# A change to a kernel

A Trainium2 kernel in raw Bass. Each change is traced through the code before it is run; then its result is given, and at the end why.

## The inputs

The reference program's inputs, by name, type and shape:

~~~text
L0_attn_hidden_states: float32 [8, 512, 128]
L0_attn_Wq: float32 [128, 128]
L0_attn_Wk: float32 [128, 128]
L0_attn_Wv: float32 [128, 128]
L0_attn_Wg: float32 [128, 128]
L0_attn_Wo: float32 [128, 128]
L0_attn_lepe_w: float32 [128, 1, 5]
L0_attn_lepe_b: float32 [128]
L0_ffn_shared_gate: float32 [256, 128]
L0_ffn_shared_up: float32 [256, 128]
L0_ffn_shared_down: float32 [128, 256]
L0_ffn_gate_w: float32 [8, 128, 256]
L0_ffn_up_w: float32 [8, 128, 256]
L0_ffn_down_w: float32 [8, 256, 128]
L0_ffn_router_w: float32 [8, 128]
L0_ffn_routing_bias: float32 [8]
~~~

## The kernel

This version passes the check below. Parts that the changes do not touch are left out, as marked.

~~~python
from contextlib import ExitStack
import numpy as np
import concourse.bass as bass
from concourse import mybir
P = 128
ALU = mybir.AluOpType
ACT = mybir.ActivationFunctionType
AX = mybir.AxisListType
F32 = mybir.dt.float32
F32R = mybir.dt.float32r
BF16 = mybir.dt.bfloat16
I32 = mybir.dt.int32
B, S, D = 8, 512, 128
T = S // P
NH, DK = 8, 16
E = 8
I = 256
HALVES = I // P
GU = 2 * I
EW = 2 * GU + I
TAPS = 5
PAD = TAPS // 2
VW = D + 2
EPS = 1e-5
LN_LINKS = 3
ROUTE_LINKS = 15
PLACE_LINKS = 6
NA = 5
GROUPS = (((1,0),(1,1),),((1,2),(1,3),(1,4),),((1,5),(1,6),(1,7),),((3,0),(3,1),),((3,2),(3,3),(3,4),),((3,5),(3,6),),((3,7),),)
NG = len(GROUPS)
XT, XB, HB, YB, GB, YG, ROOMS, POOL = 6, 5, 4, 3, 3, 3, 2, 4
PACE, HOP, NEAR = 160, 14, 10
HOP_PE, ADDRESS = 20, 11
LOADED, COLD = 4, 340
WARM = 20
LETTERS = "".join(chr(c) for c in range(35, 126) if c not in (39, 92))
URGENCY = (
    "WLFWSb^ukX}PPPnPCcJNT;RELRIJR8=6@K?didXL<:VH0&UF>CSFKJaSYsKdP]JRNN5L3reTK/]YP[UOTFBVLWXSmQM{YMeWcIMPVu]/PKNPLU"
    "9cdUP[QP=QOF.mAU[d`PiaT2RtH5OT5J_Q0POWIcIGD]Hg>Sz[ZFMQKMNUHPPT5ZXLyUPNcIDI[MV._?BEbY<]PZcWapWBRI8_P9#KMtOdZL]W"
    ";BMVRPHGw{E9H_`PCRebp=V^TVPMT`TPPJLFCXSP1iJ6h7VOtYFLTOD4iOPMVcQMNTCaE_RpLw@=PSZP]E_>}2HXW4#OS@eSVaVRQ^<Pe2MbQE"
    "[NUPAMARdDJEWGQHHKQ_TB9APPYWRPDPN?R@bPPLDJGTPI=KB8/jBWI@[GPLbGYU@;LWInDWX#P[VWfF=RLI[XQPMC_ECQQKPj=gRX#[CR|aPP"
    "fMPP@QZp[D`PILnKkQA_XJB$WQXYYQXRQTczS:LKR$K_nPHUSI@DUA_ENPL9Z>EhKfzW_c[>HdRJM4WHvHtRM7PGVPZC=Z2DPWP0^<NnPMRH@$"
    "9FOYFYbBbLNTXS;G9U2Y#PZc}CT:>PPMAOQ=dqPPbYMPE@gXYP}SrVCkcFM/OWThI>|PV>PBbITT>l9aOPpUAP,P;LOAQPLC8+S[LQ^P[cA)Ka"
    "REbO)G^5<N)ZbPK0JM=]P#cXT-KVCWPJY<:JAFQTqPY[PR[^^PjVWPOHFPJ;+V?XWJGbS^=PRGEGPLNP]M^@U;KNFyC6[_2CRFDN;YMQSPYh}R"
    "`COluH{IQ[ZB^P9.f^eXLJu>jPPHOUE`TASYPZn#?AdAWPP@;Iv7XEbWRKjL`Z[HQPhabV8CWeo0-bR@OWOSU^T}#qDoiqD`1GMT$PHjHdL>CY"
    "n}%V*YUIWUNKPvDS@]MB]:PPVfWDJPXPRKFB7Z}2cXUSF?WDUsk)JX]OZG@SHaH<EGe]LPPWLW:P0PIsJ=RbIP@J4A=L_MFaP4KU#[CJVIP=Wa"
    "1RII]6OdVPTVf9YJPV@aSEbOnHY1DLKRY_Oc^5lIPEUS2NbRJTY4M+u<SIgD_WIFVPS]MZIJMaK]QE:KaK?YPPS=Q9MLLePU9WKRUJZHKQ`QC8"
    "p@T]-XUL?hO._PP(P[IcUZ^QM@j*JBM;PHUZK5YgP3RMGgPLXM^7F3$HIQYGPP`H?E[QO1Q?O6U[:VP=RHPP[nSUDeQDWCDObHbQN<SO6:VQWI"
    "}=SFXNGF6NGQDJU@POZPH]LT[VMGOWLN#QbNPN]X8PP=LSF[`5UQ.PGMPQ;PPPR>#KDU@9GdLW[]5Y5,:GObLai8]ISOZNCLUS>LQ#Y:BIYJYU"
    "@N_V:A]WkJ<lE`OXPHLd*eYOPK:D:HE>jR@GDSVQ(BSTjE?EJ4kZJKRKHI=W?pIGFLXPHBCFbTbUR=ANPQM[MPYcSPFWFL#KcP[A>8LIqNKC%H"
    "1GTNdUG;,JGQaDFGFfPYSD0RY8]I5=DiG2?EOKVPN<NTTBP<9PULHVQFP7H4LWcZPNL5OSDD1.ZMPOIWeG>N6XAOPNNPa=PLD;TN[>ZLZFE9BQ"
    "W`DOK@EWHLDR[nOKKPJf@>PSNZMCVQJ]5?=SSPM>hC>^ELRW[N[CNB2O`P9.UWKOVUH,URG8PhV*NPO?TaC1:>Y(P;Ud[]C64RPHKYWc@URORH"
    "Pj<Q#P@dTG^:^iLP@SDUBGf<PzPf3PHRPINBKKX3KR?+tPX-PMP$PAAVqPUGLRM(TPNJiCR7Lcb2S7=RO.4.E@F[.J3RJ}J`>.=J#V@f-}4G$G"
    "O[QKDB(fI_).6f1DC4Cs,K+V/VQPKgiHzLW.N(]$PeA4qAD&0HQVQD)/j8QBCTP+UNPGr/K5M:GTn,nPVYS/Z[RHIMKW8QJL$JKSSUHY1cHTgj"
    "SW<[JR1alJOO8QG;?OsL9DBONB1=]h]1UOXjYPY#HDO^bK8O7HOPMM[_CKGF")
BLANK = 2 * T * D
def blocks(g):
    return 2 * T * len(GROUPS[g]) + E - 1
def pairs(g):
    return (blocks(g) + 1) // 2
def width(g, n):
    return min(2, blocks(g) - 2 * n)
def tiles(g):
    return T * len(GROUPS[g])
ROOM = max(blocks(g) for g in range(NG)) * P
LOADS = ([(("x", 0), 256, 1), (("squares",), 128, 1), (("router",), 4, 1), (("x", 1), 256, 1), (("tables",), 52, 1),
          (("shared",), 384, 3), (("x", 2), 256, 1)]
         + [load for n in range(E // 2) for load in ((("w", n), 768, 4), (("x", 3 + n), 256, 1))] + [(("x", 7), 256, 1)]
         + [(("blank", i), ROOM // 2, -(-ROOM // BLANK)) for i in range(2)] + [(("attn",), 320, 5), (("consts",), 640, 9)])
def group_of(l, b):
    return next(g for g, members in enumerate(GROUPS) if (l, b) in members)
class Plan:
    def __init__(self):
        self.ops, self.line = {}, {}
        self.pair, self.first_pair = [], {}
        for g in range(NG):
            self.first_pair[g] = len(self.pair)
            self.pair += [(g, n) for n in range(pairs(g))]
        self.describe()
        self.search()
    UNORDERED = ("front", "silu", "hid", "sdown", "add", "out", "scatter", "gather")
    def op(self, key, engine, length, *needs, lands=0):
        needs = [n for n in needs if n]
        if engine and key[0] not in self.UNORDERED:
            line = key[:2] if len(key) > 2 and key[0] != "tap" else key[:1]
            if line in self.line:
                needs.append(self.line[line])
            self.line[line] = key
        self.ops[key] = (engine, length, needs, lands)
    def describe(self):
        op = self.op
        at, channel = 72, 0
        for key, kb, transfers in LOADS:
            channel = max(channel, at + 150) + kb / (1.3 if key == ("shared",) else 2.8)
            at += 50 * transfers
            op(key, None, 0, lands=max(channel, at + 150) + 40)
        op(("cut_router",), "ACT", 12, ("router",))
        op(("cut_router_lo",), "DVE", 12, ("cut_router",))
        op(("cut_earlier",), "ACT", 30, ("squares",))
        op(("cut_shared",), "ACT", 53, ("shared",))
        op(("cut_shared_lo",), "DVE", 60, ("cut_shared",))
        for e in range(E):
            op(("cut_w", e), "ACT", 53, ("w", e // 2))
            op(("cut_w_lo", e), "DVE", 62, ("cut_w", e))
        op(("cut_attn",), "ACT", 64, ("attn",))
        op(("cut_attn_lo",), "DVE", 70, ("cut_attn",))
        for b in range(B):
            self.norm(1, b, ("x", b))
            self.shared(1, b)
            self.norm(2, b, *(("add", 1, b, s) for s in ("first", "second", "shared")))
            self.attention(b)
            self.norm(3, b, ("attended", b))
            self.shared(3, b)
            op(("out", b), "SP", 47, *(("add", 3, b, s) for s in ("first", "second", "shared")))
        for g in range(NG):
            self.route(g)
            self.experts(g)
        for r, (g, n) in enumerate(self.pair):
            self.routed(r, g, n)
    def norm(self, l, b, *needs):
# ... lines 121 to 125 left out
        free = ()
        if l > 1:
            free = (("turn", l - 1, b),)
        if l == 2:
            g = group_of(1, b)
            free += tuple(("scatter", g, n) for n in range(2 * tiles(g)))
        op(("norm", l, b, 0), "ACT", 80, ("shift", l, b), *free)
        op(("norm", l, b, 1), "ACT", 80, ("norm", l, b, 0))
        op(("turn", l, b), "PE", 290 if (l, b) == (1, 0) else 45, ("norm", l, b, 1), ("squares",), lands=-245 * ((l, b) == (1, 0)))
        op(("hi", l, b), "ACT", 50, ("turn", l, b))
        op(("lo", l, b), "DVE", 60, ("hi", l, b))
        if l != 2:
            op(("logits", l, b), "PE", 90, ("lo", l, b), ("cut_router_lo",))
            op(("bias", l, b), "DVE", 33, ("logits", l, b), ("tables",))
    def shared(self, l, b):
        op = self.op
        for half in range(HALVES):
            u = ("S", l, b, half)
            first = ("logits", l, b) if half == 0 else ("front", ("S", l, b, 0), 0)
            self.unit(u, ("lo", l, b), ("cut_shared_lo",), first)
            self.gated(u)
        op(("sdown", l, b), "PE", 182, ("hid", ("S", l, b, 1)))
        op(("add", l, b, "shared"), "DVE", 60, ("sdown", l, b))
    def unit(self, u, *needs, halves=2):
        if halves == 2:
            self.op(("front", u, 1), "PE", 73, *needs)
            needs = (("front", u, 1),)
        self.op(("front", u, 0), "PE", 73, *needs)
    def gated(self, u):
        self.op(("silu", u), "ACT", 50, ("front", u, 0))
        self.op(("hid", u), "DVE", 60, ("silu", u))
    def route(self, g):
        op = self.op
        logits = [("bias", *member) for member in GROUPS[g]]
        if g >= 2:
            for key in logits:
                e, length, needs, lands = self.ops[key]
                self.ops[key] = (e, length, needs + [("probs", g - 2)], lands)
        op(("clamp", g), "DVE", 32, *logits, ("weigh", g - 1) if g else None)
        op(("sigmoid", g), "ACT", 31, ("clamp", g))
        op(("inverse", g), "DVE", 47, ("clamp", g))
        op(("probs", g), "DVE", 92, ("inverse", g), ("sigmoid", g))
        op(("best", g), "DVE", 116, ("probs", g))
        op(("second", g), "DVE", 142, ("best", g))
        op(("choose", g), "DVE", 13, ("second", g))
        op(("count", g), "PE", 35, ("choose", g), ("cut_earlier",))
        op(("based", g), "DVE", 106, ("count", g), ("table", g - 1) if g else None, ("place", g - 1) if g else None)
        op(("place", g), "DVE", 74, ("based", g))
        op(("table", g), "DVE", 85, ("based", g))
        op(("weigh", g), "DVE", 53, ("second", g))
        free = ()
        if g < ROOMS:
            free = (("blank", g),)
        else:
            other = g - ROOMS
            free = (("pair_turn", self.first_pair[other] + pairs(other) - 1),)
        for n in range(2 * tiles(g)):
            op(("scatter", g, n), "POOL", 126, ("place", g), *free, ("norm", *GROUPS[g][n // 2 // T], 1), lands=200)
            free = (("scatter", g, n),)
    def experts(self, g):
        op = self.op
        done = [("store", self.first_pair[g] + n) for n in range(pairs(g))]
        for l, b in GROUPS[g]:
            for n in range(2 * T):
                op(("gather", l, b, n), "POOL", 126, *done, lands=200)
                done = [("gather", l, b, n)]
            op(("add", l, b, "first"), "DVE", 106, ("gather", l, b, 2 * T - 1), ("weigh", g))
            op(("add", l, b, "second"), "DVE", 106, ("add", l, b, "first"))
    def routed(self, r, g, n):
        op, u = self.op, ("R", r)
        def back(name, steps, *more):
            return (name, r - steps, *more) if r >= steps else None
        scattered = [("scatter", g, m) for m in range(2 * tiles(g))] if n == 0 else [("load", r - 1)]
        op(("load", r), "SP", 47, *scattered, back("pair_turn", XB), lands=190)
        if n % LOADED == 0:
            op(("regs", r), "PE", 40, ("table", g), ("front", ("R", r - 1), 0) if r >= 1 else None)
        op(("pair_turn", r), "PE", 25, ("load", r), ("squares",), ("front", ("R", r - 2), 0) if r >= 2 else None)
        op(("pair_hi", r), "ACT", 28, ("pair_turn", r), ("front", ("R", r - 2), 0) if r >= 2 else None)
        op(("pair_lo", r), "DVE", 33, ("pair_hi", r))
        cut = [("cut_w_lo", e) for e in range(E)] if r == 0 else [("front", ("R", r - 1), 0)]
        self.unit(u, ("pair_lo", r), ("regs", r - n % LOADED), *cut, halves=width(g, n))
        self.gated(u)
        op(("hidden_turn", r), "PE", 45, ("hid", u), back("hidden_turn", 1), back("down", 2))
        op(("hT_copy", r), "ACT", 48, ("hidden_turn", r), back("down", 2), lands=ADDRESS)
        op(("down", r), "PE", 90, ("hT_copy", r), back("down", 1))
        op(("y_copy", r), "ACT", 28, ("down", r), back("store", YB))
        op(("store", r), "SP", 47, ("y_copy", r), lands=190)
    def attention(self, b):
        op = self.op
        def last(name):
            return (name, b - 1) if b else None
        kv, q, vg = (("A", b, which) for which in ("KV", "Q", "VG"))
        ready = ("cut_attn_lo",), ("consts",)
        self.unit(kv, ("lo", 2, b), *ready, ("front", ("A", b - 1, "VG"), 0) if b else None)
        self.unit(q, ("front", kv, 0))
        self.unit(vg, ("front", q, 0))
        op(("k_tok", b), "ACT", 49, ("front", kv, 0), last("rope_sin"), *(("cut_w_lo", e) for e in range(E)))
        op(("v_tok", b), "ACT", 49, ("front", kv, 0), ("k_tok", b), last("kv"))
        op(("rope_cos", b), "DVE", 62, ("k_tok", b), last("kv"))
        op(("rope_sin", b), "DVE", 75, ("rope_cos", b))
        op(("rope_add", b), "DVE", 72, ("rope_sin", b))
        op(("q_cos", b), "DVE", 60, ("front", q, 0), last("q_add"))
        op(("q_sin", b), "DVE", 60, ("front", q, 0), last("q_add"))
# ... lines 229 to 267 left out
    def stage(self, key):
# ... lines 269 to 274 left out
        elif name in self.BETWEEN:
            return 0
        elif name in ("scatter", *self.ROUTING):
            return key[1]
        elif len(key) >= 3 and key[1] in (1, 2, 3) and name != "tap":
            l, b = key[1:3]
        elif len(key) >= 2:
# ... lines 282 to 305 left out
    def schedule(self, rank):
# ... lines 307 to 313 left out
        yg = [None] * YG
        self.xt_before, self.yg_before = {}, {}
        count = {"silu": 0, "hid": 0}
        free = {e: 0 for e in self.order}
# ... lines 318 to 321 left out
        for key, o in ops.items():
            for n in o[2]:
                users.setdefault(n, []).append(key)
# ... lines 325 to 384 left out
        def settle(key, t):
            name = key[0]
            if name == "front" and (key[2] == 1 or (*key[0:2], 1) not in ops):
                self.units.append(key[1])
                if key[1][0] in "RS":
                    self.hidden.append(key[1])
            if name in count:
                count[name] += 1
            if name == "sdown":
                self.shared_order.append(key[1:3])
# ... lines 395 to 408 left out
            if name == "gather" and key[3] == 0:
                i = min((i for i in range(YG) if not yg[i] or after(yg[i]) is not None),
# ... lines 411 to 417 left out
        while waiting:
            near = {}
            for key in waiting:
# ... lines 421 to 424 left out
                t = max(t, ready_at[key], free[engine])
                if key[0] in ("scatter", "gather"):
                    t = max(t, last_move + PACE)
                near.setdefault(engine, []).append((t, key))
# ... lines 429 to 441 left out
            if engine == "PE":
                if t - free[engine] > COLD and t > 1000:
# ... lines 444 to 446 left out
            free[engine] = end[key]
            if key[0] in ("scatter", "gather"):
                last_move = t
            self.order[engine].append(key)
# ... lines 451 to 453 left out
        t = self.start[key]
        return tuple(sum(1 for u in self.units if self.end.get(("front", u, j), t) + HOP <= t) for j in (1, 0))
def build(nc, x, wq, wqp, wk, wv, wg, wo, lepe_w, lepe_b, sgate, sup, sdown, gate_w, up_w, down_w,
          router, cos_f, sin_f, cos_t, sin_t, blockmask, headmask, tables, squares, out):
    plan = Plan()
    units = plan.units
    nth_unit = {u: n for n, u in enumerate(units)}
    nth_hidden = {u: n for n, u in enumerate(plan.hidden)}
    nth_shared = {lb: n for n, lb in enumerate(plan.shared_order)}
    first_pair = plan.first_pair
    with ExitStack() as ctx:
        def sb(name, shape, dt=F32):
            return ctx.enter_context(nc.sbuf_tensor(name, shape, dt))
        def ps(name, shape=(P, 512)):
            return ctx.enter_context(nc.psum_tensor(name, list(shape), F32))
        def sem(name):
            return ctx.enter_context(nc.semaphore(name))
        gu = [ps(f"gu{i}", (P, 2, 512)) for i in range(2)]
        pool_ps = [ps(f"pool{i}") for i in range(POOL)]
        w = sb("w", [P, E, EW])
        w_flat = w[:].rearrange("p e n -> p (e n)")
        sw_hi, sw_lo = sb("sw_hi", [P, GU], F32R), sb("sw_lo", [P, GU], F32R)
        swd = sb("swd", [P, I])
        raw = sb("raw", [P, E + 1, GU])
        raw_attn = sb("raw_attn", [P, NA * D + E])
        aw_hi, aw_lo = sb("aw_hi", [P, NA * D], F32R), sb("aw_lo", [P, NA * D], F32R)
        router_cut = sb("router_cut", [P, 2, E], F32R)
        QQ, KV, VG = slice(0, 2 * D), slice(2 * D, 4 * D), slice(3 * D, 5 * D)
        wo_sb = sb("wo_sb", [P, D])
        taps, tap_bias = sb("taps", [P, TAPS]), sb("tap_bias", [P, 1])
        cosf, sinf = sb("cosf", [P, S]), sb("sinf", [P, S])
        cost, sint = sb("cost", [P, T, DK]), sb("sint", [P, T, DK])
        bmask, hmask = sb("bmask", [P, D]), sb("hmask", [P, NH])
        NBMAX = ROOM // P
        tables_sb = sb("tables_sb", [P, E + E + NBMAX + E * E])
        rbias_sb, rising_sb = tables_sb[:, 0:E], tables_sb[:, E:2 * E]
        rows_sb = tables_sb[:, 2 * E:2 * E + NBMAX]
        tri_sb = tables_sb[:, 2 * E + NBMAX:].rearrange("p (e j) -> p e j", e=E)
        squares_sb = sb("squares_sb", [P, 2, P])
        ident, earlier_raw = squares_sb[:, 0], squares_sb[:, 1]
        earlier_bf, ones_bf = sb("earlier_bf", [P, P], BF16), sb("ones_bf", [P, P], BF16)
        X = sb("X", [P, B, T, D])
        xn = sb("xn", [P, B, T, D])
        xt_hi = [sb(f"xt_hi{i}", [P, S], F32R) for i in range(XT)]
        xt_lo = [sb(f"xt_lo{i}", [P, S], F32R) for i in range(XT)]
        stats, mv = sb("stats", [P, 4, T, 6]), sb("mv", [P, 4, B, T, 2])
        ve, rstd = sb("ve", [P, 4, B, T]), sb("rstd", [P, 4, B, T])
        shifts = sb("shifts", [P, 4, B, T])
        minus_half = sb("minus_half", [P, T])
        groups = range(NG)
        wsel = [sb(f"wsel{g}", [P, 2, tiles(g)]) for g in groups]
        onehot = [sb(f"onehot{g}", [P, 2, tiles(g), E]) for g in groups]
        chosen = [sb(f"chosen{g}", [P, tiles(g) + 1, E], BF16) for g in groups]
        places = [sb(f"places{g}", [P, 2, tiles(g)], I32) for g in groups]
        offsets = [sb(f"offsets{g}", [P, blocks(g)], I32) for g in groups]
        TMAX = max(tiles(g) for g in groups)
        L_of = [sb(f"L{i}", [P, TMAX, E]) for i in range(2)]
        L = [L_of[g % 2][:, 0:tiles(g)] for g in groups]
        neg, pos = [sb(name, [P, TMAX, E]) for name in ("neg", "pos")]
        pt = sb("pt", [P, 3, TMAX, E])
        pr, found, rest = [sb(name, [P, TMAX, E]) for name in ("pr", "found", "rest")]
        m_top, lead, psum2 = sb("m_top", [P, 2, TMAX]), sb("lead", [P, TMAX]), sb("psum2", [P, TMAX])
        padded, prod, base = sb("padded", [P, E], I32), sb("prod", [P, E, E]), sb("base", [P, E])
        place_f, sel_f = sb("place_f", [P, TMAX, E]), sb("sel_f", [P, 2, TMAX, E])
        spot_f = sb("spot_f", [P, 2, TMAX])
        reached, nexp = sb("reached", [P, NBMAX, E]), sb("nexp", [P, NBMAX])
        xb = [sb(f"xb{i}", [P, 2, D]) for i in range(XB)]
        xbt_hi = [sb(f"xbt_hi{i}", [P, 2 * P], F32R) for i in range(2)]
        xbt_lo = [sb(f"xbt_lo{i}", [P, 2 * P], F32R) for i in range(2)]
        gs = [sb(f"gs{i}", [P, 512]) for i in range(GB)]
        hs = [sb(f"hs{i}", [P, 512]) for i in range(HB)]
        hT = [sb(f"hT{i}", [P, 512]) for i in range(2)]
        ys = [sb(f"ys{i}", [P, 2, D]) for i in range(YB)]
        yg = [sb(f"yg{i}", [P, 2, T, D]) for i in range(YG)]
        k_rot = sb("k_rot", [P, T, D])
        v_tok = sb("v_tok", [P, T, VW])
        vT = [sb(f"vT{i}", [P, S + 2 * PAD]) for i in range(2)]
        vsum = [sb(f"vsum{i}", [P, 1]) for i in range(2)]
        ogate = [sb(f"ogate{i}", [P, S]) for i in range(2)]
        kv_bd, ks_bd = sb("kv_bd", [P, D]), sb("ks_bd", [P, NH])
        den, rden = sb("den", [P, T * NH]), sb("rden", [P, T * NH])
        rden_wide = sb("rden_wide", [P, T * NH, DK])
        conv, att, oT, k_tok, ks_, qc, qs, q_rot, rden_bc = [raw[:, n] for n in range(9)]
        k_tok, ks_ = [ap.rearrange("p (t d) -> p t d", t=T) for ap in (k_tok, ks_)]
        sorted_rows = [nc.dram_tensor(f"x_sorted{i}", [ROOM, D], F32).ap() for i in range(ROOMS)]
        x_sorted = [sorted_rows[g % ROOMS][0:blocks(g) * P] for g in groups]
        y_sorted = [nc.dram_tensor(f"y_sorted{g}", [blocks(g) * P, D], F32).ap() for g in groups]
        x_loaded = [sem(f"x_loaded{b}") for b in range(B)]
        shared_loaded, router_loaded, tables_loaded = sem("shared_loaded"), sem("router_loaded"), sem("tables_loaded")
        w_loaded = [sem(f"w_loaded{n}") for n in range(E // 2)]
        attn_loaded, const_loaded = sem("attn_loaded"), sem("const_loaded")
        squares_loaded = sem("squares_loaded")
        zero_set, blanked = sem("zero_set"), [sem(f"blanked{i}") for i in range(ROOMS)]
        router_hi_done, router_lo_done = sem("router_hi_done"), sem("router_lo_done")
        shared_hi_done, shared_lo_done = sem("shared_hi_done"), sem("shared_lo_done")
        w_hi_done, w_lo_done = sem("w_hi_done"), sem("w_lo_done")
        attn_hi_done, attn_lo_done = sem("attn_hi_done"), sem("attn_lo_done")
        earlier_done, half_set, ones_set, pads_set = sem("earlier_done"), sem("half_set"), sem("ones_set"), sem("pads_set")
        half_ready, gu_ready, silu_done, h_done = sem("half_ready"), sem("gu_ready"), sem("silu_done"), sem("h_done")
        xb_loaded = [sem(f"xb_loaded{i}") for i in range(XB)]
        y_stored = [sem(f"y_stored{i}") for i in range(YB)]
        xbt_ready, xbt_hi_done, xbt_lo_done = sem("xbt_ready"), sem("xbt_hi_done"), sem("xbt_lo_done")
        hT_ready, hT_done, y_ready, y_copied = sem("hT_ready"), sem("hT_done"), sem("y_ready"), sem("y_copied")
        shared_ready, updated = sem("shared_ready"), [sem(f"updated{b}") for b in range(B)]
        ln_link = {l: sem(f"ln_link{l}") for l in (1, 2, 3)}
        rstd_done = {l: sem(f"rstd_done{l}") for l in (1, 2, 3)}
        shift_done = {l: sem(f"shift_done{l}") for l in (1, 2, 3)}
        xn_done = {l: sem(f"xn_done{l}") for l in (1, 2, 3)}
        xnT_ready = {l: sem(f"xnT_ready{l}") for l in (1, 2, 3)}
        xt_hi_done = {l: sem(f"xt_hi_done{l}") for l in (1, 2, 3)}
        xt_lo_done = {l: sem(f"xt_lo_done{l}") for l in (1, 2, 3)}
        logits_ready = {l: sem(f"logits_ready{l}") for l in (1, 3)}
        bias_link = {l: sem(f"bias_link{l}") for l in (1, 3)}
        logits_read = {l: sem(f"logits_read{l}") for l in (1, 3)}
        clamped = sem("clamped")
        sig_done = sem("sig_done")
        route_link = sem("route_link")
        chosen_done = sem("chosen_done")
        weigh_link = sem("weigh_link")
        counts_ready = sem("counts_ready")
        counts_read = sem("counts_read")
        place_link = sem("place_link")
        pick_link = sem("pick_link")
        places_done = sem("places_done")
        offsets_done = sem("offsets_done")
        scattered = [sem(f"scattered{g}") for g in groups]
        gathered = [sem(f"gathered{b}") for b in range(B)]
        q_cos_done, q_sin_done, q_rot_done = sem("q_cos_done"), sem("q_sin_done"), sem("q_rot_done")
        k_copied, k_link, k_rot_done = sem("k_copied"), sem("k_link"), sem("k_rot_done")
        vT_done, v_tok_done, og_done = sem("vT_done"), sem("v_tok_done"), sem("og_done")
        kv_ready, kv_bd_done, den_ready, den_link = sem("kv_ready"), sem("kv_bd_done"), sem("den_ready"), sem("den_link")
        rden_done, widened, rbc_ready, rbc_done = (sem(n) for n in ("rden_done", "widened", "rbc_ready", "rbc_done"))
        conv0_done, conv_link, num_ready, att_done = sem("conv0_done"), sem("conv_link"), sem("num_ready"), sem("att_done")
        o_sum_done, oT_done, proj_ready = sem("o_sum_done"), sem("oT_done"), sem("proj_ready")
        stored = sem("stored")
        def wait(eng, s, value):
            if value > 0:
                eng.wait_ge(s, value)
        class Once:
            def __init__(self, eng):
                self.eng, self.reached = eng, {}
            def wait_ge(self, s, value):
                if value > self.reached.get(s, 0):
                    self.reached[s] = value
                    self.eng.wait_ge(s, value)
        def update(l, b, step):
            if step == "attention":
                return 4
            done = sorted(("first", "second", "shared"), key=lambda s: plan.start["add", l, b, s])
            return (0 if l == 1 else 4) + done.index(step) + 1
        def freed(n):
            u = units[n]
            if u[0] == "R":
                return (h_done, nth_hidden[u] + 1), (h_done, nth_hidden[u] + 1)
            if u[0] == "S":
                return (h_done, nth_hidden[u] + 1), (h_done, nth_hidden[u] + 1)
            b = u[1]
            return {"Q": ((q_cos_done, b + 1), (q_sin_done, b + 1)), "VG": ((vT_done, b + 1), (og_done, b + 1)),
                    "KV": ((v_tok_done, b + 1), (v_tok_done, b + 1))}[u[2]]
        def bank(u):
            return gu[nth_unit[u] % 2]
        def misc(*key):
            return pool_ps[plan.misc[key]]
        def run(engine, stages):
            for name, *key in plan.order[engine]:
                stages[name](*key)
        block = ctx.enter_context(nc.Block())
        aw_raw, router_raw = raw_attn[:, 0:NA * D], raw_attn[:, NA * D:]
        @block.sync
        def _(sp):
            once = Once(sp)
            def load_x(b):
                sp.dma_start(X[:, b], x[b].rearrange("(t p) d -> p t d", p=P)).then_inc(x_loaded[b], 16)
            def load(r):
                g, n = plan.pair[r]
                if n == 0:
                    once.wait_ge(scattered[g], 16 * 2 * tiles(g))
                wait(once, xbt_ready, r - XB + 1)
                k = width(g, n)
                sp.dma_start(xb[r % XB][:, 0:k], x_sorted[g][2 * n * P:(2 * n + k) * P].rearrange(
                    "(j p) d -> p j d", p=P)).then_inc(xb_loaded[r % XB], 16)
            def store(r):
                g, n = plan.pair[r]
                once.wait_ge(y_copied, r + 1)
                k = width(g, n)
                sp.dma_start(y_sorted[g][2 * n * P:(2 * n + k) * P].rearrange("(j p) d -> p j d", p=P),
                             ys[r % YB][:, 0:k]).then_inc(y_stored[r % YB], 16)
            def store_out(b):
                once.wait_ge(updated[b], 7)
                sp.dma_start(out[b].rearrange("(t p) d -> p t d", p=P), X[:, b]).then_inc(stored, 16)
            def blank(i):
                if i == 0:
                    once.wait_ge(zero_set, 1)
                zeros = yg[YG - 1][:].rearrange("p k t d -> p (k t d)")
                rows = sorted_rows[i].rearrange("(p n) d -> p (n d)", p=P)
                for at in range(0, ROOM, BLANK):
                    n = min(BLANK, ROOM - at)
                    sp.dma_start(rows[:, at:at + n], zeros[:, 0:n]).then_inc(blanked[i], 16)
            load_x(0)
            sp.dma_start(squares_sb[:], squares.rearrange("s p n -> p s n")).then_inc(squares_loaded, 16)
            sp.dma_start(router_raw, router).then_inc(router_loaded, 16)
            load_x(1)
            sp.dma_start(tables_sb[:], tables.to_broadcast([P, tables.shape[-1]])).then_inc(tables_loaded, 16)
            sp.dma_start(raw[:, E, 0:I], sgate).then_inc(shared_loaded, 16)
            sp.dma_start(raw[:, E, I:GU], sup).then_inc(shared_loaded, 16)
            sp.dma_start(swd[:].rearrange("p (s d) -> p s d", s=HALVES),
                         sdown.rearrange("(s p) d -> p s d", p=P)).then_inc(shared_loaded, 16)
            load_x(2)
            for n in range(E // 2):
                pair = slice(2 * n, 2 * n + 2)
                sp.dma_start(raw[:, pair, 0:I], gate_w[pair].rearrange("e p n -> p e n")).then_inc(w_loaded[n], 16)
                sp.dma_start(raw[:, pair, I:GU], up_w[pair].rearrange("e p n -> p e n")).then_inc(w_loaded[n], 16)
                for e in range(2 * n, 2 * n + 2):
                    sp.dma_start(w[:, e, 2 * GU:].rearrange("p (s d) -> p s d", s=HALVES),
                                 down_w[e].rearrange("(s p) d -> p s d", p=P)).then_inc(w_loaded[n], 16)
                load_x(3 + n)
            load_x(7)
            blank(0)
            blank(1)
            for o, src in enumerate((wq, wqp, wk, wv, wg)):
                sp.dma_start(aw_raw[:, o * D:(o + 1) * D], src).then_inc(attn_loaded, 16)
            for dst, src in ((wo_sb[:], wo), (taps[:], lepe_w.rearrange("d o k -> d (o k)")),
                             (tap_bias[:], lepe_b.rearrange("(d o) -> d o", o=1)),
                             (cosf[:], cos_f), (sinf[:], sin_f),
                             (cost[:], cos_t.rearrange("(t p) d -> p t d", p=P)),
                             (sint[:], sin_t.rearrange("(t p) d -> p t d", p=P)),
                             (bmask[:], blockmask), (hmask[:], headmask)):
                sp.dma_start(dst, src).then_inc(const_loaded, 16)
            run("SP", {"load": load, "store": store, "out": store_out})
            once.wait_ge(stored, 16 * B)
        @block.tensor
        def _(pe):
            once = Once(pe)
            held = {}
            def take(bank, done, value):
                if bank in held:
                    once.wait_ge(*held[bank])
                held[bank] = (done, value)
            def product3(dst, w_h, w_l, m_h, m_l, start, stop):
                pe.matmul(dst, w_h, m_h, start=start, stop=False)
                pe.matmul(dst, w_l, m_h, start=False, stop=False)
                return pe.matmul(dst, w_h, m_l, start=False, stop=stop)
            expert = {}
            def find_experts(r):
                g, n = plan.pair[r]
                if n == 0:
                    once.wait_ge(offsets_done, g + 1)
                end = min(n + LOADED, pairs(g))
                _, found = nc.values_load_multi_w_load_instructions(
                    offsets[g][0:1, 2 * n:min(2 * end, blocks(g))], engines=[mybir.EngineType.PE],
                    min_val=0, max_val=(E - 1) * EW, skip_runtime_bounds_check_because=(
                        "the first of the E bases is zero, so of E bases 1 to E lie at or under a block's first row"))
                for i in range(end - n):
                    expert[r + i] = found[2 * i:2 * i + 2]
            def pair_turn(r):
                once.wait_ge(xb_loaded[r % XB], 16 * (r // XB + 1))
                m = plan.misc["pair_turn", r]
                take(m, xbt_lo_done, r + 1)
                for j in range(width(*plan.pair[r])):
                    mm = pe.transpose(pool_ps[m][:, j * P:(j + 1) * P], xb[r % XB][:, j], ident)
                mm.then_inc(xbt_ready, 1)
            def front(u, j):
                if nth_unit[u] >= 2:
                    once.wait_ge(*freed(nth_unit[u] - 2)[j])
                dst = bank(u)
                if u[0] == "R":
                    r = u[1]
                    once.wait_ge(xbt_lo_done, r + 1)
# ... lines 722 to 729 left out
                elif u[0] == "S":
# ... lines 731 to 810 left out
            def count(g):
                once.wait_ge(chosen_done, g + 1)
                if g == 0:
                    once.wait_ge(earlier_done, 1)
# ... lines 815 to 869 left out
        def _(act):
            once = Once(act)
            def copy(dst, src, ready, value, done, *free):
                once.wait_ge(ready, value)
                for s, n in free:
# ... lines 875 to 903 left out
            def round_xn(l, b):
                free = ()
                if plan.xt_before[l, b]:
                    free = ((gu_ready, nth_unit[plan.xt_before[l, b]] + 1),)
                copy(xt_hi[plan.xt_of[l, b]][:], misc("turn", l, b)[:], xnT_ready[l], b + 1, xt_hi_done[l], *free)
# ... lines 909 to 938 left out
                wait(once, att_done, b - 1)
                once.wait_ge(pads_set, 1)
                nc.scalar.activation(vT[b % 2][:, PAD:PAD + S], bank(u)[:, 0], ACT.Copy,
                                     accum_out=vsum[b % 2][:]).then_inc(vT_done, 1)
            def out_gate(b):
                u = ("A", b, "VG")
                copy(ogate[b % 2][:], bank(u)[:, 1], gu_ready, nth_unit[u] + 1, og_done, (oT_done, b - 1))
            def first_tap(b):
                once.wait_ge(vT_done, b + 1)
                wait(once, o_sum_done, b)
                if b == 0:
                    once.wait_ge(const_loaded, 144)
                nc.scalar.activation(conv, vT[b % 2][:, 0:S], ACT.Identity, bias=tap_bias[:, 0:1],
                                     scale=taps[:, 0:1]).then_inc(conv0_done, 1)
            def widen(b):
                copy(rden_wide[:], rden[:].rearrange("p (n o) -> p n o", o=1).to_broadcast([P, T * NH, DK]), rden_done,
                     b + 1, widened, (rbc_ready, b))
            def spread_rden(b):
                copy(rden_bc, misc("spread", b)[:], rbc_ready, b + 1, rbc_done, (att_done, b), (shared_lo_done, 1))
            def cut_weights(e):
                once.wait_ge(w_loaded[e // 2], 64)
                nc.scalar.activation(w[:, e, 0:GU].bitcast(F32R), raw[:, e], ACT.Copy).then_inc(w_hi_done, 1)
            def cut_router():
                once.wait_ge(router_loaded, 16)
                nc.scalar.activation(router_cut[:, 0], router_raw, ACT.Copy).then_inc(router_hi_done, 1)
            def cut_shared():
                once.wait_ge(shared_loaded, 48)
                nc.scalar.activation(sw_hi[:], raw[:, E], ACT.Copy).then_inc(shared_hi_done, 1)
            def cut_earlier():
                once.wait_ge(squares_loaded, 16)
                nc.scalar.activation(earlier_bf[:], earlier_raw, ACT.Copy).then_inc(earlier_done, 1)
            def cut_attn():
                once.wait_ge(attn_loaded, 80)
                nc.scalar.activation(aw_hi[:], aw_raw, ACT.Copy).then_inc(attn_hi_done, 1)
            run("ACT", {"cut_router": cut_router, "cut_shared": cut_shared, "cut_earlier": cut_earlier,
                        "cut_w": cut_weights, "cut_attn": cut_attn, "norm": normalize, "hi": round_xn,
                        "sigmoid": sigmoids, "pair_hi": pair_hi, "silu": silu, "hT_copy": hT_copy, "y_copy": y_copy,
                        "k_tok": keys, "v_tok": values, "vT": values_T, "og": out_gate, "conv0": first_tap,
                        "widen": widen, "rden_bc": spread_rden})
        @block.gpsimd
        def _(pool):
            once = Once(pool)
            def root(l, b):
                once.wait_ge(ln_link[l], (b + 1) * LN_LINKS)
                nc.gpsimd.tensor_tensor(rstd[:, l, b], ve[:, l, b], minus_half[:], ALU.pow).then_inc(rstd_done[l], 1)
            def pace(*key):
                half_through, through = plan.through(key)
                wait(once, half_ready, half_through)
                wait(once, gu_ready, through)
            def scatter(g, n):
                t, k = n // 2, n % 2
                l, b = GROUPS[g][t // T]
                once.wait_ge(xn_done[l], b + 1)
                once.wait_ge(places_done, g + 1)
                if n == 0 and g < ROOMS:
                    once.wait_ge(blanked[g], 16 * -(-ROOM // BLANK))
                if n == 0 and g >= ROOMS:
                    once.wait_ge(xbt_ready, first_pair[g - ROOMS] + pairs(g - ROOMS))
                pace("scatter", g, n)
                nc.gpsimd.indirect_dma_start(
                    x_sorted[g], bass.IndirectOffsetOnAxis(places[g][:, k, t:t + 1], 0),
                    xn[:, b, t % T], None).then_inc(scattered[g], 16)
            def gather(l, b, n):
                g = group_of(l, b)
                k, t = n // T, n % T
                slot = plan.yg_of[l, b]
                if n == 0:
                    last = first_pair[g] + pairs(g) - 1
                    for i in range(YB):
                        once.wait_ge(y_stored[i], 16 * ((last - i) // YB + 1))
                    old = plan.yg_before[l, b]
                    if old:
                        once.wait_ge(updated[old[1]], update(*old, "second"))
                    elif slot == YG - 1:
                        for i in range(ROOMS):
                            once.wait_ge(blanked[i], 16 * -(-ROOM // BLANK))
                at = GROUPS[g].index((l, b)) * T + t
                pace("gather", l, b, n)
                nc.gpsimd.indirect_dma_start(
                    yg[slot][:, k, t], None, y_sorted[g],
                    bass.IndirectOffsetOnAxis(places[g][:, k, at:at + 1], 0)).then_inc(gathered[b], 16)
            nc.gpsimd.memset(ones_bf[:], 1.0).then_inc(ones_set, 1)
            nc.gpsimd.memset(minus_half[:], -0.5).then_inc(half_set, 1)
            nc.gpsimd.memset(yg[YG - 1][:], 0.0).then_inc(zero_set, 1)
            nc.gpsimd.memset(vT[0][:], 0.0)
            nc.gpsimd.memset(vT[1][:], 0.0)
            nc.gpsimd.memset(v_tok[:], 1.0).then_inc(pads_set, 1)
            once.wait_ge(half_set, 1)
            run("POOL", {"root": root, "scatter": scatter, "gather": gather})
        @block.vector
        def _(dve):
            once = Once(dve)
            v = nc.vector
            def link(s, n):
                wait(once, s, n)
            def pair_lo(r):
                once.wait_ge(xbt_hi_done, r + 1)
                if r >= 2:
                    once.wait_ge(gu_ready, nth_unit["R", r - 2] + 1)
                n = width(*plan.pair[r]) * P
                v.tensor_tensor(xbt_lo[r % 2][:, 0:n], misc("pair_turn", r)[:, 0:n], xbt_hi[r % 2][:, 0:n].bitcast(F32),
                                ALU.subtract).then_inc(xbt_lo_done, 1)
            def hidden(u):
                n = nth_hidden[u]
                once.wait_ge(silu_done, n + 1)
                if n >= HB:
                    old = plan.hidden[n - HB]
                    if old[0] == "R":
                        once.wait_ge(hT_ready, old[1] + 1)
                    else:
                        once.wait_ge(shared_ready, nth_shared[old[1:3]] + 1)
                if u[0] == "R":
                    k = width(*plan.pair[u[1]])
                    v.tensor_tensor(hs[n % HB][:].rearrange("p (j i) -> p j i", j=2)[:, 0:k],
                                    gs[n % GB][:].rearrange("p (j i) -> p j i", j=2)[:, 0:k], bank(u)[:, 0:k, I:GU],
                                    ALU.mult).then_inc(h_done, 1)
                else:
                    v.tensor_tensor(hs[n % HB][:], gs[n % GB][:], bank(u)[:, 1], ALU.mult).then_inc(h_done, 1)
            def flat(ap):
                return ap.rearrange("p t d -> p (t d)")
            def add(l, b, step):
                if step == "shared":
                    once.wait_ge(shared_ready, nth_shared[l, b] + 1)
                    wait(once, updated[b], update(l, b, "shared") - 1)
                    v.scalar_tensor_tensor(out=flat(X[:, b]), in0=misc("sdown", l, b)[:], scalar=0.5, in1=flat(X[:, b]),
                                           op0=ALU.mult, op1=ALU.add).then_inc(updated[b], 1)
                    return
                g, k = group_of(l, b), ("first", "second").index(step)
                if k == 0:
                    once.wait_ge(gathered[b], 16 * 2 * T * (1 if l == 1 else 2))
                    once.wait_ge(weigh_link, 3 * (g + 1))
                wait(once, updated[b], update(l, b, step) - 1)
                at = GROUPS[g].index((l, b)) * T
                for t in range(T):
                    ins = v.scalar_tensor_tensor(out=X[:, b, t], in0=yg[plan.yg_of[l, b]][:, k, t],
                                                 scalar=wsel[g][:, k, at + t:at + t + 1], in1=X[:, b, t],
                                                 op0=ALU.mult, op1=ALU.add)
                ins.then_inc(updated[b], 1)
# ... lines 1077 to 1309 left out
def shape_constants():
# ... lines 1311 to 1318 left out
    return {
# ... lines 1320 to 1325 left out
        "block_rows": np.arange(ROOM // P, dtype=f) * f(P),
# ... lines 1327 to 1353 left out
~~~

## The check

Each version is built for the chip and then run in the instruction-level simulator with its race detector on. The run must end, and the outputs must be finite and agree with the reference within bounds. A version can fail by a data race, a semaphore race, a deadlock, NaN or inf, wrong values, a read of memory that it has not written, or a refusal by the build. The simulator fills memory that was never written with NaN and refuses most reads of bytes that still belong to an earlier tile.

## Change 1, to the kernel above

~~~diff
--- before.py
+++ after.py
@@ -66,7 +66,7 @@
 LOADS = ([(("x", 0), 256, 1), (("squares",), 128, 1), (("router",), 4, 1), (("x", 1), 256, 1), (("tables",), 52, 1),
           (("shared",), 384, 3), (("x", 2), 256, 1)]
          + [load for n in range(E // 2) for load in ((("w", n), 768, 4), (("x", 3 + n), 256, 1))] + [(("x", 7), 256, 1)]
-         + [(("blank", i), ROOM // 2, -(-ROOM // BLANK)) for i in range(2)] + [(("attn",), 320, 5), (("consts",), 640, 9)])
+         + [(("attn",), 320, 5), (("consts",), 640, 9)])
 def group_of(l, b):
     return next(g for g, members in enumerate(GROUPS) if (l, b) in members)
 class Plan:
@@ -174,9 +174,7 @@
         op(("table", g), "DVE", 85, ("based", g))
         op(("weigh", g), "DVE", 53, ("second", g))
         free = ()
-        if g < ROOMS:
-            free = (("blank", g),)
-        else:
+        if g >= ROOMS:
             other = g - ROOMS
             free = (("pair_turn", self.first_pair[other] + pairs(other) - 1),)
         for n in range(2 * tiles(g)):
@@ -668,8 +666,6 @@
                                  down_w[e].rearrange("(s p) d -> p s d", p=P)).then_inc(w_loaded[n], 16)
                 load_x(3 + n)
             load_x(7)
-            blank(0)
-            blank(1)
             for o, src in enumerate((wq, wqp, wk, wv, wg)):
                 sp.dma_start(aw_raw[:, o * D:(o + 1) * D], src).then_inc(attn_loaded, 16)
             for dst, src in ((wo_sb[:], wo), (taps[:], lepe_w.rearrange("d o k -> d (o k)")),
@@ -990,8 +986,6 @@
                 l, b = GROUPS[g][t // T]
                 once.wait_ge(xn_done[l], b + 1)
                 once.wait_ge(places_done, g + 1)
-                if n == 0 and g < ROOMS:
-                    once.wait_ge(blanked[g], 16 * -(-ROOM // BLANK))
                 if n == 0 and g >= ROOMS:
                     once.wait_ge(xbt_ready, first_pair[g - ROOMS] + pairs(g - ROOMS))
                 pace("scatter", g, n)
@@ -1009,9 +1003,6 @@
                     old = plan.yg_before[l, b]
                     if old:
                         once.wait_ge(updated[old[1]], update(*old, "second"))
-                    elif slot == YG - 1:
-                        for i in range(ROOMS):
-                            once.wait_ge(blanked[i], 16 * -(-ROOM // BLANK))
                 at = GROUPS[g].index((l, b)) * T + t
                 pace("gather", l, b, n)
                 nc.gpsimd.indirect_dma_start(
~~~

### Trace

1. The diff, hunk by hunk.
   - `LOADS`: the two `("blank", i)` entries go, so the plan has no such ops; the modelled times of `attn` and `consts` move earlier.
   - `route`: for g < ROOMS (groups 0 and 1) the first scatter loses its need `("blank", g)`; for g >= 2 the `pair_turn` need stays.
   - sync block: the calls `blank(0)` and `blank(1)` go. They wrote `sorted_rows[0]` and `sorted_rows[1]` (DRAM `x_sorted0/1`) from `yg[YG - 1]` and raised `blanked[i]`.
   - `scatter`: the wait on `blanked[g]` goes.
   - `gather`: the wait on `blanked` for slot YG-1 goes.

2. Do any waits on `blanked` remain without an increment? The printed waits were in `scatter` and `gather`, and both are removed. `def blank(i)` stays but is not called; its `once.wait_ge(zero_set, 1)` goes with it. `run("SP", {...})` maps only load, store and out, and `LOADS` ops have engine None, so no stage lookup for "blank" arises from the printed lines. No deadlock follows here.

3. Does the plan still resolve its names? `op` collects needs as keys; `("blank", g)` was named only in `route` among the printed lines, and that need is gone. `free` starts as `()` and for g < 2 stays `()` at n = 0, then becomes `(("scatter", g, n),)`. This is well formed.

4. What did the blanking provide for DRAM? `sorted_rows[i]` is `nc.dram_tensor(f"x_sorted{i}", [ROOM, D], F32)`, with no input kind, so nothing fills it from the host. Sizes: the largest group has 3 members, so `blocks` = 2*4*3+8-1 = 31 and ROOM = 31*128 = 3968 rows. A two-member group has 2*4*2+7 = 23 blocks, 2944 rows.

5. Which rows do the scatters write? Group 0 is `((1,0),(1,1))`, tiles(0) = 8. Scatter n runs 0..15, each moving 128 rows `xn[:, b, t % T]` to `places[0][:, k, t:t+1]`. That is 16*128 = 2048 rows out of 2944. Places come from per-expert counts padded to whole blocks (`padded`, `base`), the reason for the E-1 = 7 extra blocks. So at least 896 rows are never scattered: expert tails and unused blocks past the last expert. Group 1, three members: 24*128 = 3072 of 3968, again 896 left.

6. Which rows do the loads read? For pair r = 0, (g, n) = (0, 0), k = 2: `x_sorted[0][0:256]` into `xb[0]`. n runs to pairs(0)-1 = 11, where width is min(2, 23-22) = 1: rows 2816..2943. So all 2944 rows are read, unconditionally, the 896 unscattered ones included. Nothing in `load` skips blocks past the used count; `offsets` picks only the expert's weights.

7. Who else could write those rows before the read? `scatter` and the removed `blank` are the only printed writers of `sorted_rows`/`x_sorted`. Lines 815 to 869 are PE and 875 to 938 are ACT; neither is shown writing it, and the printed stage maps of SP and POOL contain no other one. For group 0, room 0 has no earlier user. So the bytes hold the simulator's NaN fill, and the DMA of `load` reads them.

8. Does the read itself fail, or do the NaNs merely travel? The check says memory never written is filled with NaN, while the refusal it states concerns bytes still belonging to an earlier tile. These are named DRAM tensors, not pool tiles, so the load gets NaN in `xb[r % XB]`. Question: can a padding row's NaN stay confined to its row and never be gathered?

9. Follow it. `pair_turn` does `pe.transpose(pool_ps[m][:, j*P:(j+1)*P], xb[r % XB][:, j], ident)`. The Trainium skill's TensorE page describes this as a pass with the data as one operand and identity as the other, `out = in.T @ identity`. Taken as arithmetic, the contraction over the 128 rows would multiply a NaN row by the identity's zeros, and 0*NaN is NaN, so a partial block's genuine rows would be spoiled. If the transpose is a pure move (the PSUM page has transposes writing the input dtype uncast), NaN stays in its own column of the transpose.

10. Take the milder reading further. `xbt_hi`/`xbt_lo` have features on partitions and rows on the free axis. The routed front of lines 722 to 729 is left out, but `hidden` reads `bank(u)[:, 0:k, I:GU]` with gate in the lower part of each 512 columns, so the output has rows on partitions and GU = 512 columns: tokens are the stationary side. A NaN row gives a NaN output partition only. Then `hs` has NaN in that partition, `hidden_turn` transposes `hs` into `hT`, and `down` yields NaN in that row of `ys`. Stored to `y_sorted`, this row is never gathered, as gathers use `places`, which name genuine rows. Under the pure-move reading NaN is confined to rows that no output uses, unless the run checks intermediates for finiteness: the check's outputs must be finite, and an engine result of NaN on the way can be flagged.

11. Reuse of rooms: group 2 takes room 0 with ROOMS = 2 after group 0's last `pair_turn`; its padding rows hold group 0's or 1's finite data, or remaining NaN, rows 2944..3967 (31 blocks against 23) included. The original blanked all ROOM rows, so the blanking served these too. Its stale finite rows were already tolerated, so the values of padding rows did not matter except that they be finite. That fits a purpose of keeping NaN out, not of keeping zeros.

12. The `yg` slot. `memset(yg[YG - 1][:], 0.0)` remains on Pool, raising `zero_set`, now with no waiter. The first gather into slot 2 writes those bytes through a DMA from the Pool queue. Does anything order memset and gather? The GPSIMD page warns that consecutive Pool instructions are no barrier between cores. But `gather` waits at n = 0 on `y_stored` for every slot, many steps later, with no edge from the memset directly. `half_set` at 1 covers the preceding `minus_half` memset, not this one; `pads_set` is raised by a later memset on the same queue and is waited on by ACT before `vT`. A layer-1 gather may precede that, so this ordering is only doubtful, a possible race behind the NaN finding.

13. Weighing. Certain on every schedule: `load` for groups 0 and 1 reads at least 896 unwritten rows each, giving NaN in `xb` and through `pair_turn`, `pair_hi`, `front` and `silu`. That is met at the first expert's partial block, before any gather into slot 2. The forecast is that NaN turns up on the way, with the memset-to-gather race as the lesser possibility.

Verdict before the run: it produces NaN or inf (chance of passing: 6 in 100).

### Result

The version produced NaN or inf.

~~~text
NonfiniteError: x_sorted0 has 7808 nan elements, 23.828125%
~~~

## Why change 1 failed

Another version passed the same check. Against the failing version (the hunks that bear on the fault; 5 others are left out):

~~~diff
--- before.py
+++ after.py
@@ -66,7 +68,7 @@
 LOADS = ([(("x", 0), 256, 1), (("squares",), 128, 1), (("router",), 4, 1), (("x", 1), 256, 1), (("tables",), 52, 1),
           (("shared",), 384, 3), (("x", 2), 256, 1)]
          + [load for n in range(E // 2) for load in ((("w", n), 768, 4), (("x", 3 + n), 256, 1))] + [(("x", 7), 256, 1)]
-         + [(("attn",), 320, 5), (("consts",), 640, 9)])
+         + [(("blank", i), ROOM // 2, -(-ROOM // BLANK)) for i in range(2)] + [(("attn",), 320, 5), (("consts",), 640, 9)])
 def group_of(l, b):
     return next(g for g, members in enumerate(GROUPS) if (l, b) in members)
 class Plan:
@@ -174,7 +176,9 @@
         op(("table", g), "DVE", 85, ("based", g))
         op(("weigh", g), "DVE", 53, ("second", g))
         free = ()
-        if g >= ROOMS:
+        if g < ROOMS:
+            free = (("blank", g),)
+        else:
             other = g - ROOMS
             free = (("pair_turn", self.first_pair[other] + pairs(other) - 1),)
         for n in range(2 * tiles(g)):
@@ -666,6 +671,8 @@
                                  down_w[e].rearrange("(s p) d -> p s d", p=P)).then_inc(w_loaded[n], 16)
                 load_x(3 + n)
             load_x(7)
+            blank(0)
+            blank(1)
             for o, src in enumerate((wq, wqp, wk, wv, wg)):
                 sp.dma_start(aw_raw[:, o * D:(o + 1) * D], src).then_inc(attn_loaded, 16)
             for dst, src in ((wo_sb[:], wo), (taps[:], lepe_w.rearrange("d o k -> d (o k)")),
@@ -981,17 +988,25 @@
                 half_through, through = plan.through(key)
                 wait(once, half_ready, half_through)
                 wait(once, gu_ready, through)
+            parts = []
+            def part_moves():
+                if parts:
+                    once.wait_ge(parted, len(parts))
+                parts.append(nc.gpsimd.memset(spare, 0).then_inc(parted, 1))
             def scatter(g, n):
                 t, k = n // 2, n % 2
                 l, b = GROUPS[g][t // T]
                 once.wait_ge(xn_done[l], b + 1)
                 once.wait_ge(places_done, g + 1)
+                if n == 0 and g < ROOMS:
+                    once.wait_ge(blanked[g], 16 * -(-ROOM // BLANK))
                 if n == 0 and g >= ROOMS:
                     once.wait_ge(xbt_ready, first_pair[g - ROOMS] + pairs(g - ROOMS))
                 pace("scatter", g, n)
                 nc.gpsimd.indirect_dma_start(
                     x_sorted[g], bass.IndirectOffsetOnAxis(places[g][:, k, t:t + 1], 0),
                     xn[:, b, t % T], None).then_inc(scattered[g], 16)
+                part_moves()
             def gather(l, b, n):
                 g = group_of(l, b)
                 k, t = n // T, n % T
@@ -1003,11 +1018,15 @@
                     old = plan.yg_before[l, b]
                     if old:
                         once.wait_ge(updated[old[1]], update(*old, "second"))
+                    elif slot == YG - 1:
+                        for i in range(ROOMS):
+                            once.wait_ge(blanked[i], 16 * -(-ROOM // BLANK))
                 at = GROUPS[g].index((l, b)) * T + t
                 pace("gather", l, b, n)
                 nc.gpsimd.indirect_dma_start(
                     yg[slot][:, k, t], None, y_sorted[g],
                     bass.IndirectOffsetOnAxis(places[g][:, k, at:at + 1], 0)).then_inc(gathered[b], 16)
+                part_moves()
             nc.gpsimd.memset(ones_bf[:], 1.0).then_inc(ones_set, 1)
             nc.gpsimd.memset(minus_half[:], -0.5).then_inc(half_set, 1)
             nc.gpsimd.memset(yg[YG - 1][:], 0.0).then_inc(zero_set, 1)
~~~

The removed lines `blank(0)` and `blank(1)` were the only printed writes that covered every row of `sorted_rows[i]`. Group 0 has 2*4*2+7 = 23 blocks, 2944 rows. Its 16 scatters write 16*128 = 2048 of them, so 896 padding rows keep the simulator's NaN. `load` reads all 23 blocks in pairs, with no skip.

The message fits one such load: 7808 is 23.828125% of 32768, and 32768 = 256*128, one two-block pair. 7808/128 = 61 rows, so 61 unscattered rows lay in that pair. Which pair is not named. The deciding rule comes from the task's check (unwritten memory is NaN) and the message.

The repair's two `blank` calls write the rows. The restored `blanked[g]` wait in `scatter` puts the zeros before the scatters; the `LOADS` entries and the `("blank", g)` need only model that order in the plan. The restored wait in `gather` keeps slot `YG - 1` intact while blanking reads it. This cures the unwritten read. `parted` and `spare` do not concern it.

On a chip the rows would hold leftover bytes. The printed gathers fetch only rows named by `places`, but whether a leftover NaN would spread through `pe.transpose` is settled neither by the code nor by the Trainium skill; not run.

The trace in hindsight. The forecast was right, by the real cause. Steps 5 to 7 decided it: 2944 rows read, 2048 written, no other printed writer. Step 8 is false in "so the load gets NaN in `xb[r % XB]`": the message names `x_sorted0`, so the NaN was reported at the DRAM source. Step 13 repeats this in "giving NaN in `xb` and through `pair_turn`, `pair_hi`, `front` and `silu`", and calls it certain: the message shows no NaN past `x_sorted0`. Step 11 is false in "its padding rows hold group 0's or 1's finite data": room 0 served only group 0 before group 2, since rooms go by `g % ROOMS`. Steps 9 and 10 rested on the left-out front and a guess about the transpose; the result leaves them open. Step 12's memset-to-gather doubt is not tested by the result; in the passing version `blank(0)` waits on `zero_set`, and the first `gather` into that slot waits on `blanked`.

To carry over. When a change drops the initial fill of a scatter destination, compare the rows that the scatters write with the rows that later loads read, padding included; any row read and not scattered needs another writer.
